# A change to a kernel

A Trainium2 kernel in raw Bass. Each change is traced through the code before it is run; then its result is given, and at the end why.

## The inputs

From the reference program:

~~~python
kernel_name = 'mk_adaln_ffn_d2_seqx_r8_0a114b'
~~~

The reference program's inputs, by name, type and shape:

~~~text
x: float32 [32, 32, 256]
cond_2048: float32 [32, 256]
L0_cond_b: float32 [256]
L0_ffn_attn_norm_w: float32 [256]
L0_ffn_q_w: float32 [2048, 256]
L0_ffn_k_w: float32 [512, 256]
L0_ffn_v_w: float32 [512, 256]
L0_ffn_o_w: float32 [256, 2048]
L0_ffn_q_norm_w: float32 [128]
L0_ffn_k_norm_w: float32 [128]
L0_ffn_ffn_norm_w: float32 [256]
L0_ffn_gate_w: float32 [8, 256]
L0_ffn_wg: float32 [8, 176, 256]
L0_ffn_wu: float32 [8, 176, 256]
L0_ffn_wd: float32 [8, 256, 176]
L1_cond_ada_w: float32 [256, 1536]
L1_cond_ada_b: float32 [1536]
L1_cond_qkv_w: float32 [256, 6144]
L1_cond_qkv_b: float32 [6144]
L1_cond_out_w: float32 [2048, 256]
L1_cond_out_b: float32 [256]
L1_cond_ffn_w1: float32 [256, 1024]
L1_cond_ffn_b1: float32 [1024]
L1_cond_ffn_w2: float32 [1024, 256]
L1_cond_ffn_b2: float32 [256]
L1_ffn_A: float32 [8, 64, 256]
L1_ffn_B: float32 [8, 256, 64]
L1_ffn_Wr: float32 [8, 256]
L1_ffn_br: float32 [8]
~~~

## The kernel

This version passes the check below. Parts that the changes do not touch are left out, as marked.

~~~python
from contextlib import ExitStack
import numpy as np
import concourse.bass as bass
from concourse import mybir
ALU = mybir.AluOpType
ACT = mybir.ActivationFunctionType
F32 = mybir.dt.float32
U32 = mybir.dt.uint32
F32R = mybir.dt.float32r
AX_X = mybir.AxisListType.X
P = 128
D = 256
DH = 128
DK = D // P
BATCH, SEQ = 32, 32
TOK = BATCH * SEQ
TILES = TOK // P
BT = P // SEQ
HQ, HKV = 16, 4
REP = HQ // HKV
BANK = 512
CHUNKS = TOK // BANK
CB = BANK // SEQ
CT = BANK // P
# ... lines 25 to 28 left out
MI = EI // P
GROUPS = HQ // 4
MLP = 4 * D
MM = MLP // P
RANK = 64
ER = NE * RANK
MR = ER // P
NADA = 6 * DK
# ... lines 37 to 41 left out
SS = 3
# ... lines 43 to 55 left out
def build_program(nc, x_tok, x_T, cond_T, cols, consts, rope_w, w_qkv0, w_o0, w_gate0, w_moe, w_ada,
                  w_attn1, w_ffn1, w_lora, w_r, out):
    with ExitStack() as ctx:
        def sb(name, shape, dt=F32):
            return ctx.enter_context(nc.sbuf_tensor(name, shape, dt))
        def sem(name):
            return ctx.enter_context(nc.semaphore(name))
# ... lines 63 to 68 left out
        ada = sb("ada", [P, NADA, BATCH])
        xT = sb("xT", [P, DK, TOK])
        yT = sb("yT", [P, DK, TOK])
# ... lines 72 to 78 left out
        strm_hi = sb("strm_hi", [P, SS, 4, P], F32R)
        strm_lo = sb("strm_lo", [P, SS, 4, P], F32R)
        raw_s = sb("raw_s", [P, SS * STREAM])
        work = sb("work", [P, 9728])
        bd = sb("bd", [P, 2, 16, BT, SEQ])
        pT = sb("pT", [P, HQ, SEQ])
        sm_s = sb("sm_s", [P, 16, SEQ])
        sm_e = sb("sm_e", [P, 16, SEQ])
# ... lines 87 to 100 left out
        ps = ctx.enter_context(nc.psum_tensor("ps", [P, 8, BANK], F32))
        comb_dram = nc.dram_tensor("comb_dram", [2, NE, TOK], F32, kind="Internal").ap()
        def c_(name, k=0, n=1):
            return col[:, COLS[name][0] + k:COLS[name][0] + k + n]
# ... lines 105 to 115 left out
        def carve(sizes):
            at, found = 0, []
# ... lines 118 to 124 left out
        PAIR = 2
# ... lines 126 to 143 left out
        qT1, kT1 = carve([4 * BANK, 4 * BANK])
        v1_ = work[:, 8 * BANK:16 * BANK]
        v1 = v1_.rearrange("p (r t n) -> p r t n", r=2, t=CT)
# ... lines 147 to 162 left out
        def flat(ap):
            return ap.rearrange("p a b -> p (a b)")
        def f32(ap):
            return ap.bitcast(F32)
        def batches(ap, n):
            return ap.rearrange("p (b l) -> p b l", b=n)
        def over(ap, n):
            return ap.unsqueeze(len(ap.shape)).broadcast_to([*ap.shape, n])
# ... lines 171 to 190 left out
        s_out1 = sem("out1")
# ... lines 192 to 202 left out
        s_piece_hi = sem("piece_hi")
        s_slice_hi = sem("slice_hi")
        s_squares = sem("squares")
        s_yrstd = sem("yrstd")
        s_s0_taken = sem("s0_taken")
# ... lines 208 to 214 stand in the diff
        s_ln2st = sem("ln2st")
        s_l2rstd = sem("l2rstd")
        s_xturn = sem("xturn")
        s_toep = sem("toep")
        s_y_act = sem("y_act")
# ... lines 220 to 242 left out
        s_xT1_copied = sem("xT1_copied")
        s_s1 = sem("s1")
        s_q1_copied = sem("q1_copied")
        s_pv1 = sem("pv1")
        s_pv1_hi = sem("pv1_hi")
        s_s1_shifted = sem("s1_shifted")
# ... lines 249 to 269 left out
        s_ada_ready = sem("ada_ready")
# ... lines 271 to 277 left out
        s_x1_ready = sem("x1_ready")
        s_z_ready = sem("z_ready")
        s_xn1_ready = sem("xn1_ready")
        s_pv1_lo = sem("pv1_lo")
# ... lines 282 to 286 left out
        s_bd1 = sem("bd1")
# ... lines 288 to 294 left out
        QK = NPROJ - 1
        ORDER = (QK - 1, *range(QK - 1), QK)
        QK_BANK = (2, 3, 0, 1, 2)
        Y_FIRST, Y_REST = slice(0, 2), slice(2, TILES)
        U = GROUPS * CHUNKS
# ... lines 300 to 303 left out
        HD = DH // 2
# ... lines 305 to 311 left out
        def parts_of(n, f):
# ... lines 313 to 315 left out
            return strm_hi[:, f % SS], strm_lo[:, f % SS]
        def conv_out(q, b, tiles):
            c, s = divmod(q, PAIR)
            rows = slice(SEQ * b, SEQ * (b + 1))
            src = ps[SEQ * q:SEQ * (q + 1), 4:8, :].rearrange("p e (i t b) -> p e i t b", i=SEQ // 2, b=BT)
            dst = hid[rows].rearrange("p t (e s i c) -> p s c e i t", e=4, s=PAIR, c=2)
            return dst[:, s, c, :, :, tiles], src[:, :, :, tiles, b]
# ... lines 323 to 328 stand in the diff
            return (s_out1, 4 * (u + 1)) if s == 3 else (s_proj1, 12 * u + 4 * (s + 1))
        @block.sync
        def _(sp):
            sp.dma_start(col[:], cols).then_inc(ld_cols, 16)
            sp.dma_start(cst[:], consts).then_inc(ld_consts, 16)
            sp.dma_start(xT[:], x_T).then_inc(ld_x, 16)
# ... lines 335 to 353 left out
            def spread(dst, layer, m, width, done_sem, s=slice(0, TOK)):
                lo, at = m * P, 0
                parts = []
                while at < P:
                    e = (lo + at) // width
                    n = min(P - at, (e + 1) * width - lo - at)
                    parts.append((e, at, n))
                    at += n
                if len(parts) == 1:
                    e, at, n = parts[0]
                    parts = [(e, 0, n // 2), (e, n // 2, n - n // 2)]
                for e, at, n in parts:
                    sp.dma_start(dst[at:at + n, :], comb_dram[layer, e:e + 1, s].broadcast_to([n, s.stop - s.start])).then_inc(done_sem, 16)
# ... lines 367 to 388 left out
            for f in range(SS, MM + MR - 1):
                sp.wait_ge(s_slice_lo, MI + f - SS + 1)
                src = w_ffn1[f] if f < MM else w_lora[f - MM]
                sp.dma_start(raw_t[:, f % SS, 0:2 * D], src).then_inc(ld_slice[f % SS], 16)
# ... lines 393 to 405 left out
        def _(pool):
            G = nc.gpsimd
            done = [0]
            def link(ins):
                done[0] += 1
                ins.then_inc(s_pool_chain, 1)
                pool.wait_ge(s_pool_chain, done[0])
            def inv_root(dst, src, n, scale, eps, done_sem):
                link(G.tensor_scalar(dst, src, scale, eps, ALU.mult, ALU.add))
                G.tensor_tensor(dst, dst, half[:, 0:n], ALU.pow).then_inc(done_sem, 1)
            def piece_lo(i, raw, slot):
                pool.wait_ge(s_piece_hi, i + 1)
                G.tensor_tensor(flat(w_lo[:, slot]), raw, flat(f32(w_hi[:, slot])),
                                ALU.subtract).then_inc(s_piece_lo, 1)
            def slice_lo(n, f, parts, last=True):
                pool.wait_ge(s_slice_hi, n + 1)
                hi, lo = parts_of(n, f)
                ins = G.tensor_tensor(flat(lo[:, 0:parts, :]), raw_t[:, f % SS, 0:parts * P],
                                      flat(f32(hi[:, 0:parts, :])), ALU.subtract)
                if last:
                    ins.then_inc(s_slice_lo, 1)
            link(G.memset(half[:], -0.5))
            pool.wait_ge(s_toep, BT)
            for i in range(NPROJ):
                piece_lo(i, raw0(i), i)
            def stats0(t):
# ... lines 432 to 435 left out
                for a, n in ((0, HKV), (HKV, HQ)):
# ... lines 437 to 440 left out
                    dst = nrt[:, t % 2, a:a + n]
                    link(G.tensor_scalar(dst, ssq[:, t % 2, a:a + n], r, r, ALU.mult, ALU.mult))
                    link(G.tensor_scalar(dst, dst, 1.0 / DH, 1e-6, ALU.mult, ALU.add))
                    link(G.tensor_tensor(dst, dst, half[:, 0:n], ALU.pow))
                    G.tensor_scalar(nrm[:, t % 2, a:a + n], dst, r, 1.0 if a == 0 else DH ** -0.5,
# ... lines 446 to 454 stand in the diff
            def moe_slice_lo(f):
                slice_lo(f, f, 4, last=False)
                G.tensor_tensor(down_lo[:, f % SS, :], raw_t[:, f % SS, 2 * D:3 * D], f32(down_hi[:, f % SS, :]),
                                ALU.subtract).then_inc(s_slice_lo, 1)
            for f in range(SS):
# ... lines 460 to 464 left out
            def mod_lo(n, t, src, done_sem):
                pool.wait_ge(s_mod_hi, n + 1)
                G.tensor_tensor(act_lo[:, :, t * P:(t + 1) * P], src.rearrange("p (m n) -> p m n", m=DK),
                                f32(act_hi[:, :, t * P:(t + 1) * P]), ALU.subtract).then_inc(done_sem, 1)
            for c in range(CHUNKS):
                for t in range(c * CT, (c + 1) * CT + 2):
# ... lines 471 to 473 left out
                    if t >= c * CT + 2:
                        mod_lo(t - 2, t - 2, mt[:, t % 2, :], s_xn1_ready)
# ... lines 476 to 493 left out
            G.tensor_tensor(flat(strm_lo[:, MM % SS, 2:4, :]), raw_t[:, 0, 2 * D:3 * D],
                            flat(f32(strm_hi[:, MM % SS, 2:4, :])), ALU.subtract).then_inc(s_slice_lo, 1)
# ... lines 496 to 498 left out
        def _(act):
            A = nc.scalar.activation
            squares = [0]
            def square(src, n, total):
                if squares[0] >= 3:
                    act.wait_ge(s_squares, squares[0] - 2)
                A(junk[:, squares[0] % 3, 0:n], src, ACT.Square, accum_out=total).then_inc(s_squares, 1)
                squares[0] += 1
            def piece_hi(i, raw_slot, slot):
                act.wait_ge(ld_piece[raw_slot], 16 * ((i - NPROJ) // RAWS + 2))
                A(flat(w_hi[:, slot]), raw_p[:, raw_slot, :], ACT.Copy).then_inc(s_piece_hi, 1)
            def slice_hi(n, f, parts, last=True):
                uses = f // SS + 1 if n < MI else (MI - 1 - f % SS) // SS + 1 + f // SS + 1
                act.wait_ge(ld_slice[f % SS], 16 * uses)
                ins = A(flat(parts_of(n, f)[0][:, 0:parts, :]), raw_t[:, f % SS, 0:parts * P], ACT.Copy)
                if last:
                    ins.then_inc(s_slice_hi, 1)
            def moe_slice_hi(f):
                slice_hi(f, f, 4, last=False)
                A(down_hi[:, f % SS, :], raw_t[:, f % SS, 2 * D:3 * D], ACT.Copy).then_inc(s_slice_hi, 1)
# ... lines 519 to 522 left out
            act.dma_start(shifts[SEQ * (BT - 1):P, 0:run - SEQ], flat_w(BT - 1, run - SEQ)).then_inc(ld_shifts, 16)
            edge_w = bass.AP(tensor=cols.tensor, offset=cols.offset + (P - 1) * NCOLS + COLS["convw"][0] + SEQ,
                             ap=[[1, SEQ], [1, SEQ]])
            act.dma_start(shifts[SEQ * (BT - 1):P, run - SEQ:run], edge_w).then_inc(ld_shifts, 16)
            def piece0_hi(i):
                act.wait_ge(ld_piece[i] if i < RAWS else ld_late[i - RAWS], 16)
                A(flat(w_hi[:, i]), raw0(i), ACT.Copy).then_inc(s_piece_hi, 1)
            def take_conv(tiles):
                for q in range(PAIR):
                    for b in range(BT):
                        A(*conv_out(q, b, tiles), ACT.Copy).then_inc(s_y_act, 1)
            def take_y(t):
                act.wait_ge(s_ytok_T, t + 1)
                for m in range(DK):
                    A(act_hi[:, m, t * P:(t + 1) * P], ps[:, Y_BANK, m * P:(m + 1) * P], ACT.Copy,
                      scale=c_("anw", m)).then_inc(s_yhi, 1)
            def square_y(t):
                square(hid[:, t, :], D, stat[:, t:t + 1])
            def exp0(t):
                act.wait_ge(s_s0_shifted, t + 1)
                A(sm_e[:], sm_s[:], ACT.Exp).then_inc(s_e0, 1)
            def take_proj(t, k):
                n = NPROJ * t + k
                act.wait_ge(s_proj0, n + 1)
                src = ps[:, k % 4, :]
                if k == NPROJ - 1:
# ... lines 549 to 551 left out
                    A(v0[:, t % 2, :], src, ACT.Copy, scale=stat[:, 8 + t:9 + t]).then_inc(s_v0_ready, 1)
# ... lines 553 to 557 left out
                A(raw[:, k, :], src, ACT.Copy).then_inc(s_raw_ready, 1)
                if k == 0 and t >= 1:
                    exp0(t - 1)
                at = 4 * k
                for h in range(4):
                    square(src[:, h * DH:(h + 1) * DH], DH, ssq[:, t % 2, at + h:at + h + 1])
            def take_qkT(t):
                if t >= 1:
                    act.wait_ge(s_s0, t)
                for k in range(QK):
                    f = QK * t + k
                    act.wait_ge(s_qkT_in_psum, f + 1)
                    A(qkT[:, k * BANK:(k + 1) * BANK], ps[:, QK_BANK[k], :], ACT.Copy).then_inc(s_qkT_copied, 1)
# ... lines 571 to 574 left out
            def take_pv0(t):
                if t >= 1:
                    act.wait_ge(s_o0_head, HQ * t)
                for b in range(BT):
                    act.wait_ge(s_pv0, BT * t + b + 1)
# ... lines 580 to 611 left out
            A(rt[:, 2], rt[:, 1], ACT.Exp).then_inc(s_gexp, 1)
            moe_slice_hi(1)
            moe_slice_hi(2)
            def hidden_hi(n):
# ... lines 616 to 618 left out
                A(hid_hi[:, n % 2, :], hm[:, n % 3, :], ACT.Copy).then_inc(s_hm_hi, 1)
            def gate(n):
# ... lines 621 to 623 left out
                A(sg[:, n % 2, :], ps[:, 4 + 2 * (n % 2), :], ACT.Silu).then_inc(s_sg_ready, 1)
# ... lines 625 to 627 left out
            for c in range(CHUNKS):
                A(cmbT[0:NE, c * BANK:(c + 1) * BANK], ps[0:NE, 2 + c, :], ACT.Copy).then_inc(s_combT_ready, 1)
# ... lines 630 to 642 left out
            def take_x1(t):
                act.wait_ge(s_zT, t + 1)
                src = ps[:, 6 + t % 2, 0:D].rearrange("p (m n) -> p m n", m=DK)
                A(xT[:, :, t * P:(t + 1) * P], src, ACT.Copy).then_inc(s_xT1_copied, 1)
            def mod_hi(n, t, src):
                act.wait_ge(s_mod, n + 1)
                A(act_hi[:, :, t * P:(t + 1) * P], src.rearrange("p (m n) -> p m n", m=DK),
                  ACT.Copy).then_inc(s_mod_hi, 1)
            def take_proj1(u):
                j = u // CHUNKS
                for k in range(12):
# ... lines 654 to 660 left out
                    src = ps[:, n % 2, :]
                    if k < 8:
                        if k == 0 and u >= 1:
                            act.wait_ge(s_s1, u)
                        dst, b = (qT1, "bq") if k < 4 else (kT1, "bk")
                        h = k % 4
                        A(dst[:, h * BANK:(h + 1) * BANK], src, ACT.Identity,
# ... lines 668 to 685 stand in the diff
            for t in range(CT + 1):
                if t < CT:
                    take_x1(t)
                if t >= 1:
                    mod_hi(t - 1, t - 1, mt[:, (t - 1) % 2, :])
            for u in range(U + 1):
                if u < U:
# ... lines 693 to 695 left out
                if u < U:
                    act.wait_ge(s_s1_shifted, u + 1)
                    A(sm_e[:], sm_s[:], ACT.Exp, scale=DH ** -0.5).then_inc(s_e1, 1)
# ... lines 699 to 701 left out
                if u < U:
# ... lines 703 to 707 left out
                if u == U - 1:
                    act.wait_ge(s_proj1, 12 * (U - 2))
                    act.wait_ge(s_out1, 4 * (U - 2))
                    for f in range(4):
                        slice_hi(MI + f, f, 4)
            for t in range(CT):
                act.wait_ge(s_x2T, t + 1)
                A(x2s[:, t, :], ps[:, 2 + t % 2, 0:D], ACT.Copy).then_inc(s_x2s_copied, 1)
            act.wait_ge(s_out1, 4 * U)
# ... lines 717 to 720 left out
            for t in range(CT, TILES):
                act.wait_ge(s_x2T, t + 1)
                A(x2s[:, t, :], ps[:, 2 + t % 2, 0:D], ACT.Copy).then_inc(s_x2s_copied, 1)
            for n, (m, c) in enumerate(FFN):
# ... lines 725 to 730 left out
                A(g32[:, n % 2, :], ps[:, 4 + n % 4, :], ACT.Gelu, bias=c_("b1", m)).then_inc(s_gelu, 1)
# ... lines 732 to 734 left out
                A(w_hi2[:, n % 4, :], g32[:, n % 2, :], ACT.Copy).then_inc(s_ghi, 1)
                if n in (4, 6):
                    slice_hi(MI + n // 2 + 4, n // 2 + 4, 4)
                if n == 8:
                    slice_hi(MI + MM, MM, 2)
                    act.wait_ge(ld_tail, 32)
                    A(flat(strm_hi[:, MM % SS, 2:4, :]), raw_t[:, 0, 2 * D:3 * D], ACT.Copy).then_inc(s_slice_hi, 1)
                if n in (10, 12):
                    slice_hi(MI + MM + n // 2 - 4, MM + n // 2 - 4, 2)
            def x4_hi(c):
                s = slice(c * BANK, (c + 1) * BANK)
                for m in range(DK):
                    act.wait_ge(s_x4_ready, DK * c + m + 1)
                    A(act_hi[:, m, s], xT[:, m, s], ACT.Copy).then_inc(s_x4_hi, 1)
            def router_exp(c):
                act.wait_ge(s_rsh, c + 1)
                A(rt[:, 2, c * CT:(c + 1) * CT], rt[:, 1, c * CT:(c + 1) * CT], ACT.Exp).then_inc(s_rexp, 1)
            def take_ups(first, end):
                for n in range(first, end):
                    act.wait_ge(s_lora_up, n + 1)
                    A(h1[:, n, :], ps[:, 4 + n % 4, :], ACT.Copy).then_inc(s_up_copied, 1)
            def take_selT(c):
                act.wait_ge(s_selT_psum, CT * (c + 1))
                A(selT[0:NE, c * BANK:(c + 1) * BANK], ps[0:NE, c, :], ACT.Copy).then_inc(s_selT_ready, 1)
# ... lines 759 to 768 left out
        def _(dve):
            done = [0]
            V = nc.vector
            def link(ins):
                done[0] += 1
                ins.then_inc(s_dve_chain, 1)
                dve.wait_ge(s_dve_chain, done[0])
# ... lines 776 to 782 left out
            for m in range(DK):
                for c in range(CHUNKS):
                    s = slice(c * BANK, (c + 1) * BANK)
                    V.transpose(yT[:, m, s], xT[:, m, s]).then_inc(s_xturn, 1)
            dve.wait_ge(ld_shifts, 16 * (BT + 1))
            every = "p i m l -> p (i m) l"
            for r in range(4):
                i = slice(r * SEQ // 4, (r + 1) * SEQ // 4)
                n = DK * SEQ // 4
                src = shifts.rearrange("p (i m l) -> p i m l", i=SEQ, m=DK)[:, i].rearrange(every)[:, :, ::-1]
                dst = toep[:, i].rearrange("p i m s l -> p (i m) s l")
# ... lines 794 to 799 left out
            def y_lo(t):
                dve.wait_ge(s_yhi, DK * (t + 1))
                s = slice(t * P, (t + 1) * P)
                for m in range(DK):
                    V.scalar_tensor_tensor(act_lo[:, m, s], ps[:, Y_BANK, m * P:(m + 1) * P], c_("anw", m),
                                           f32(act_hi[:, m, s]), ALU.mult, ALU.subtract).then_inc(s_ylo, 1)
# ... lines 806 to 816 left out
            def rope(t):
                for k in range(QK):
                    m = QK * t + k
                    at = (k + 1) % QK
                    dve.wait_ge(s_raw_ready, QK * t + at + 1)
                    src = raw[:, at, :]
# ... lines 823 to 825 left out
                    if k == QK - 1:
                        dve.wait_ge(s_nrm_ready, 2 * t + 1)
                        link(V.tensor_tensor(kn.rearrange("p (h d) -> p h d", h=4), src.rearrange("p (h d) -> p h d", h=4),
                                             over(nrm[:, t % 2, 0:HKV], DH), ALU.mult))
                        src = kn
                        i = 2
                    s4 = src.rearrange("p (h d) -> p h d", h=4)
# ... lines 833 to 835 left out
                    V.tensor_tensor(q4, s4, rep(tables[:, i, :], 4), ALU.mult)
                    link(V.tensor_tensor(r4.rearrange(halves, x=2), s4.rearrange(halves, x=2)[:, :, ::-1, :],
                                         rep(tables[:, i + 1, :], 4).rearrange(halves, x=2), ALU.mult))
                    V.tensor_tensor(q4, q4, r4, ALU.add).then_inc(s_roped, 1)
                    dve.wait_ge(s_roped, m + 1)
            def softmax_ratio(e_sem, e_count):
                dve.wait_ge(e_sem, e_count)
                link(V.tensor_reduce(sm_d[:], sm_e[:], AX_X, ALU.add))
                link(V.reciprocal(sm_r[:], sm_d[:]))
                link(V.tensor_tensor(sm_e[:], sm_e[:], over(sm_r[:], SEQ), ALU.mult))
            def softmax0_tail(t):
                softmax_ratio(s_e0, t + 1)
                if t >= 1:
                    dve.wait_ge(s_pv0, BT * t)
# ... lines 850 to 860 stand in the diff
                V.tensor_tensor(sm_s[:], ps[:, 4, :].rearrange("p (h k) -> p h k", h=HQ),
                                over(nrm[:, t % 2, HKV:HKV + HQ], SEQ), ALU.mult).then_inc(s_s0_taken, 1)
                dve.wait_ge(s_s0_taken, t + 1)
                link(V.tensor_reduce(sm_m[:], sm_s[:], AX_X, ALU.max))
                V.tensor_tensor(sm_s[:], sm_s[:], over(sm_m[:], SEQ), ALU.subtract).then_inc(s_s0_shifted, 1)
# ... lines 866 to 871 left out
            def to_h2(t):
                dve.wait_ge(s_hnT, t + 1)
                s = slice(t * P, (t + 1) * P)
                for m in range(DK):
                    V.tensor_scalar(h2[:, m, s], ps[:, t % 3, m * P:(m + 1) * P], c_("fnw", m), None,
# ... lines 877 to 879 left out
                V.tensor_tensor(act_lo[:, :, s], h2[:, :, s], f32(act_hi[:, :, s]), ALU.subtract).then_inc(s_h2_ready, 1)
            for s in range(TILES + 1):
                if s >= 1:
                    softmax0_head(s - 1)
                    if s == TILES:
                        for t in range(3):
                            norm_h(t)
                    softmax0_tail(s - 1)
                if s < TILES:
# ... lines 889 to 896 stand in the diff
                if s == TILES:
                    for t in range(TILES - 2):
                        to_h2(t)
                        if t + 3 < TILES - 1:
                            norm_h(t + 3)
                if s < TILES - 1:
                    y_lo(s + 1)
                if s >= 1:
                    dve.wait_ge(s_o0_head, HQ * s)
                    dve.wait_ge(s_squares, (4 * QK + 1) * (s - 1) + 1)
                    V.tensor_tensor(hid[:, s - 1, :], ps[:, 7, 0:D], hid[:, s - 1, :], ALU.add).then_inc(s_hid_attn, 1)
# ... lines 908 to 910 left out
            def shifted(logits, bias, g=slice(0, TILES)):
                src = logits
                if bias is not None:
                    link(V.tensor_tensor(rt[:, 0, g], logits, rep(bias, g.stop - g.start), ALU.add))
                    src = rt[:, 0, g]
                link(V.tensor_reduce(bst[:, g, 0], src, AX_X, ALU.max))
                return V.tensor_tensor(rt[:, 1, g], src, over(bst[:, g, 0], NE), ALU.subtract)
            def probs(g=slice(0, TILES)):
                link(V.tensor_reduce(bst[:, g, 1], rt[:, 2, g], AX_X, ALU.add))
                link(V.reciprocal(bst[:, g, 2], bst[:, g, 1]))
                link(V.tensor_tensor(rt[:, 3, g], rt[:, 2, g], over(bst[:, g, 2], NE), ALU.mult))
                for t in range(g.start, g.stop):
                    ins = V.max(rt[:, 4, t, :], rt[:, 3, t, :])
                link(ins)
                for t in range(g.start, g.stop):
                    ins = V.max_index(ridx[:, t, :], rt[:, 4, t, :], rt[:, 3, t, :])
                link(ins)
                link(V.tensor_copy(rt[:, 5, g], ridx[:, g]))
            def one_hot(dst, k, g=slice(0, TILES)):
# ... lines 930 to 942 left out
            V.tensor_tensor(rt[:, 9], rt[:, 7], rt[:, 8], ALU.add).then_inc(s_comb, 1)
            def weigh(n):
# ... lines 945 to 952 left out
                V.tensor_tensor(hid_lo[:, n % 2, :], hm[:, n % 3, :], f32(hid_hi[:, n % 2, :]),
                                ALU.subtract).then_inc(s_hm_ready, 1)
# ... lines 955 to 965 left out
            def residual1(a):
# ... lines 967 to 970 left out
                V.tensor_tensor(xres[:, t2, :], xres[:, t2, :], hid[:, t2, :], ALU.add).then_inc(s_x1_ready, 1)
            def ln_stats(src, t, done_sem):
                link(V.bn_stats(bst[:, t, 0:6], src))
                V.bn_aggr(bst[:, t, 6:8], bst[:, t, 0:6]).then_inc(done_sem, 1)
            def ln_apply(dst, src, t, r, done_sem):
                V.tensor_scalar(dst, src, bst[:, t, 6:7], stat[:, r + t:r + t + 1], ALU.subtract,
                                ALU.mult).then_inc(done_sem, 1)
            def modulate(src, n, t, dst, ring, scale, shift, done_sem):
                four = "p (m b l) -> p m b l"
                b4 = slice(BT * t, BT * (t + 1))
                m4 = dst.rearrange(four, m=DK, b=BT)
                if t >= ring:
                    dve.wait_ge(done_sem, t - ring + 1)
                link(V.tensor_tensor(m4, src.rearrange(four, m=DK, b=BT),
                                     over(ada[:, scale * DK:(scale + 1) * DK, b4], SEQ), ALU.mult))
                V.tensor_tensor(m4, m4, over(ada[:, shift * DK:(shift + 1) * DK, b4], SEQ), ALU.add).then_inc(s_mod, 1)
            def ln1(tiles):
                a = tiles[0]
                for t in range(a, a + CT + 2):
                    if t < a + CT:
                        if t % 2 == 0:
                            residual1(t // 2)
                        dve.wait_ge(s_x1_ready, t // 2 + 1)
# ... lines 994 to 998 left out
                        ln_apply(z[:, (t - 1) % 2, :], xres[:, t - 1, :], t - 1, 32, s_z_ready)
                    if t >= a + 2:
                        dve.wait_ge(s_zT, t - 1)
                        modulate(ps[:, 4 + t % 2, 0:D], t - 2, t - 2, mt[:, t % 2, :], 2, 1, 0, s_xn1_ready)
            ln1(range(0, CT))
# ... lines 1004 to 1018 stand in the diff
                for m in range(DK):
                    dst, src = yT[:, m, c * BANK:(c + 1) * BANK], ps[:, 6 + m, :]
                    if j == 0:
                        ins = V.tensor_copy(dst, src)
# ... lines 1023 to 1032 stand in the diff
                dve.wait_ge(s_xT1_copied, TILES)
                for m in ms:
                    gated(yT[:, m, c * BANK:(c + 1) * BANK], 2, "outb", c, m).then_inc(s_x2_ready, 1)
            def hidden_lo(n):
                dve.wait_ge(s_ghi, n + 1)
                V.tensor_tensor(w_lo2[:, n % 4, :], g32[:, n % 2, :], f32(w_hi2[:, n % 4, :]),
                                ALU.subtract).then_inc(s_glo, 1)
# ... lines 1040 to 1056 left out
            for u in range(U + 1):
                if u >= 1:
                    low_heads(u - 1, (0, 1))
                if u == U:
                    residual2(0, (0,))
                if u < U:
                    softmax1_head(u)
                if u >= 1:
                    low_heads(u - 1, (2,))
                if u == U:
                    residual2(0, (1,))
# ... lines 1068 to 1075 stand in the diff
                if u >= 1:
                    add_out(u - 1)
            residual2(1, range(DK))
            norm2(1)
            for n in range(2, NF):
                hidden_lo(n)
            def router1(c):
                g = slice(c * CT, (c + 1) * CT)
                dve.wait_ge(s_rlog, CT * (c + 1))
                shifted(ps[:, c, 0:CT * NE].rearrange("p (t e) -> p t e", t=CT), c_("br", 0, NE), g).then_inc(s_rsh, 1)
# ... lines 1086 to 1088 left out
                V.scalar_tensor_tensor(rt[:, 9, g], rt[:, 7, g], 1.0 / RANK, over(rt[:, 4, g, 0], NE), ALU.mult,
                                       ALU.mult).then_inc(s_wsel, 1)
            dve.wait_ge(s_x2_ready, DK * CHUNKS)
            for c in range(CHUNKS):
                s = slice(c * BANK, (c + 1) * BANK)
# ... lines 1094 to 1098 left out
                for m in range(DK):
                    dve.wait_ge(s_x4_hi, DK * c + m + 1)
                    V.tensor_tensor(act_lo[:, m, s], xT[:, m, s], f32(act_hi[:, m, s]),
                                    ALU.subtract).then_inc(s_x4_split, 1)
            router1(1)
            def add_lora(c):
                dve.wait_ge(s_hmk_used, MR * (c + 1))
                for a in range(c * CT // 2, (c + 1) * CT // 2):
                    t2 = slice(2 * a, 2 * a + 2)
                    V.tensor_tensor(xres[:, t2, :], ps[:, (a + 2) % 4, :].rearrange("p (b n) -> p b n", b=2),
                                    xres[:, t2, :], ALU.add).then_inc(s_y_ready, 1)
# ... lines 1110 to 1120 left out
        def _(pe):
            mm = nc.tensor.matmul
# ... lines 1123 to 1133 left out
            for m in range(DK):
                for g in range(PAIR):
                    for r in range(2):
                        at = r * BANK // 2
                        for q in range(2 * PAIR):
                            c, s = divmod(q, PAIR)
                            pick = ident.rearrange("p (g s i c) -> p g s c i", g=PAIR, s=PAIR, c=2)[:, g, s, c]
                            dst = ps[SEQ * q:SEQ * (q + 1), 4 + PAIR * m + g, at:at + BANK // 2]
# ... lines 1142 to 1144 left out
            for i in range(SEQ):
# ... lines 1146 to 1148 left out
                for m in range(DK):
                    for g in range(PAIR):
                        rows = slice(2 * SEQ * g, 2 * SEQ * (g + 1))
                        at = i // 2 * BATCH
# ... lines 1153 to 1156 left out
            def conv_taken(rounds):
                pe.wait_ge(s_y_act, PAIR * BT * rounds)
                pe.wait_ge(s_y_dve, PAIR * BT * rounds)
# ... lines 1160 to 1194 left out
            def scores0(t):
                if t == 0:
                    pe.wait_ge(s_ada_ready, 1)
                    pe.wait_ge(s_mask_ready, 2)
                if t >= 1:
                    pe.wait_ge(s_s0_taken, t)
                    pe.wait_ge(s_pv0_copied, BT * t)
# ... lines 1202 to 1211 left out
            def pv0(t):
# ... lines 1213 to 1216 left out
                for j in range(HKV):
                    for b in range(BT):
                        rows = slice(SEQ * b, SEQ * (b + 1))
# ... lines 1220 to 1225 left out
            def oproj(t):
                pe.wait_ge(s_pv0_copied, BT * (t + 1))
# ... lines 1228 to 1255 left out
            for s in range(TILES + 1):
                if s < TILES:
                    proj(s, range(NPROJ - 2 if s >= 1 else NPROJ))
                if s == 0:
# ... lines 1260 to 1265 left out
                    last.then_inc(s_ada_mm, 1)
# ... lines 1267 to 1292 left out
            def halves(slice_parts, part, s):
                hi, lo = slice_parts
# ... lines 1295 to 1332 left out
            def turn_z(t):
                pe.wait_ge(s_z_ready, t + 1)
                if t >= 2:
                    pe.wait_ge(s_mod, t - 1)
                    pe.wait_ge(s_xT1_copied, t - 1)
# ... lines 1338 to 1341 left out
                last.then_inc(s_zT, 1)
            def proj1(u):
                j, c = divmod(u, CHUNKS)
                s = slice(c * BANK, (c + 1) * BANK)
                pe.wait_ge(s_xn1_ready, CT * (c + 1))
# ... lines 1347 to 1357 stand in the diff
                        h = slice((k % 4) * DH, (k % 4 + 1) * DH)
                        terms = [(w_hi[:, w, m, h], w_lo[:, w, m, h], act_hi[:, m, s], act_lo[:, m, s]) for m in range(DK)]
                    else:
                        t = tokens(c * CT + k - 8)
# ... lines 1362 to 1388 stand in the diff
                i = 4 * (u // CHUNKS) + 3
                w = i % WSLOTS
                pe.wait_ge(s_pv1_lo, n + 1)
                if h == 0:
                    pe.wait_ge(s_piece_lo, NPROJ + i + 1)
                    if u >= 1:
                        pe.wait_ge(s_acc1, DK * u)
                for m in range(DK):
                    at = (h % 2) * D + m * P
                    last = split_mm(ps[:, 6 + m, :], [(w_hi[:, w, h // 2, at:at + P], w_lo[:, w, h // 2, at:at + P],
                                                       flat(strm_hi[:, n % SS]), flat(strm_lo[:, n % SS]))],
                                    start=(h == 0), stop=(h == 3))
                last.then_inc(s_out1, 1)
            def turn_x2(c):
                pe.wait_ge(s_x2_ready, DK * (c + 1))
                for t in range(c * CT, (c + 1) * CT):
                    if t >= 2:
                        pe.wait_ge(s_x2s_copied, t - 1)
                    if t in (4, 5):
                        pe.wait_ge(s_mod, TILES + t - 1)
                    for m in range(DK):
                        last = nc.tensor.transpose(ps[:, 2 + t % 2, m * P:(m + 1) * P], xT[:, m, tokens(t)], ident)
                    last.then_inc(s_x2T, 1)
# ... lines 1412 to 1427 left out
            pe.wait_ge(s_x1_ready, 1)
            for t in range(CT):
                keep_warm((14, 14, 6, 14)[t], 0)
                turn_z(t)
            keep_warm(16, 0)
            pe.wait_ge(s_x1_ready, 2)
# ... lines 1434 to 1461 stand in the diff
                keep_warm((4, 8, 8, 18)[t], 5)
            def ffn_up(n):
                m, c = FFN[n]
                s = slice(c * BANK, (c + 1) * BANK)
                if c == 0:
# ... lines 1467 to 1471 left out
            def ffn_down(n):
                m, c = FFN[n]
                pe.wait_ge(s_glo, n + 1)
                hi, lo = parts_of(MI + m, m)
                for d in range(DK):
                    last = split_mm(ps[:, 2 * c + d, :], [(hi[:, DK + d, :], lo[:, DK + d, :],
# ... lines 1478 to 1480 left out
            for n in range(NF + 2):
                if n == 3:
                    ffn_down(1)
                if n == 2:
                    pe.wait_ge(s_acc1, DK * U)
                if n < NF:
                    ffn_up(n)
                if n == 0:
                    keep_warm(14, 1)
                    turn_x2(1)
# ... lines 1491 to 1509 left out
            def lora_up(n):
# ... lines 1511 to 1518 left out
                f, part = (MM, DK) if m == MR - 1 else (MM + m, 0)
                split_mm(ps[:, 4 + n % 4, :], halves(parts_of(MI + f, f), part, s)).then_inc(s_lora_up, 1)
            def lora_down(n):
                m, c = LORA[n]
                pe.wait_ge(s_hmk_ready, n + 1)
                rows = raw_t[:, 1, 2 * D:3 * D] if m == MR - 1 else raw_t[:, (MM + m) % SS, D:2 * D]
# ... lines 1525 to 1555 left out
        np.tile(causal, (BT, 1)), np.tile(np.arange(NE), (P, 1))], axis=1).astype(np.float32)
def kernel(**inputs):
# ... lines 1558 to 1562 left out
    turn = np.roll(np.arange(DH), -(DH // 2))
# ... lines 1564 to 1604 left out
~~~

## The check

Each version is built for the chip and then run in the instruction-level simulator with its race detector on. The run must end, and the outputs must be finite and agree with the reference within bounds. A version can fail by a data race, a semaphore race, a deadlock, NaN or inf, wrong values, a read of memory that it has not written, or a refusal by the build. The simulator fills memory that was never written with NaN and refuses most reads of bytes that still belong to an earlier tile.

## Change 1, to the kernel above

~~~diff
--- before.py
+++ after.py
@@ -208,7 +208,6 @@
         s_roped = sem("roped")
         s_nrm_ready = sem("nrm_ready")
         s_ada_mm = sem("ada_mm")
-        s_bd_zero = sem("bd_zero")
         s_frstd = sem("frstd")
         s_lnst = sem("lnst")
         s_lrstd = sem("lrstd")
@@ -323,6 +322,12 @@
         def raw0(i):
             return raw_p[:, i, :] if i < RAWS else raw_x[:, i - RAWS, :]
         Y_BANK = 3
+        def heads_out(u, h):
+            n = 4 * u + h
+            at = (h // 2) * D
+            src = ps[:, 2 + 2 * (h % 2):4 + 2 * (h % 2), at:at + D]
+            hi, lo = (flat(w[:, n % SS]).rearrange("p (i n) -> p i n", i=2) for w in (strm_hi, strm_lo))
+            return src, hi, lo
         def piece_free(i):
             j, s = divmod(i - WSLOTS, 4)
             u = CHUNKS * j + CHUNKS - 1
@@ -446,9 +451,6 @@
                                     ALU.mult, ALU.mult).then_inc(s_nrm_ready, 1)
             for t in range(TILES):
                 stats0(t)
-                if t == 0:
-                    pool.wait_ge(s_ada_mm, 1)
-                    G.memset(bd[:], 0.0).then_inc(s_bd_zero, 1)
             for t, n in ((0, TILES - 1), (TILES - 1, 1)):
                 pool.wait_ge(s_squares, (4 * QK + 1) * TILES + t + n)
                 inv_root(stat[:, 24 + t:24 + t + n], stat[:, 16 + t:16 + t + n], n, 1.0 / D, 1e-6, s_frstd)
@@ -668,18 +670,20 @@
                           bias=c_(b, 4 * j + h)).then_inc(s_q1_copied, 1)
                     else:
                         if k == 8 and u >= 2:
-                            act.wait_ge(s_pv1, 4 * (u - 1))
+                            act.wait_ge(s_pv1, 2 * (u - 1))
                         A(v1[:, u % 2, k - 8, :], src, ACT.Copy).then_inc(s_q1_copied, 1)
                 if u == 0:
                     mod_hi(TILES - 1, TILES - 1, mt[:, 1, :])
             def take_pv1(u, heads):
                 for h in heads:
                     n = 4 * u + h
-                    act.wait_ge(s_pv1, n + 1)
+                    act.wait_ge(s_pv1, 2 * (u + 1))
                     if n >= SS:
                         act.wait_ge(s_out1, n - SS + 1)
-                    A(flat(strm_hi[:, n % SS]), ps[:, 4 + n % 2, :], ACT.Identity,
-                      bias=c_("bv", 4 * (u // CHUNKS) + h)).then_inc(s_pv1_hi, 1)
+                    if h >= 2:
+                        act.wait_ge(s_pv1_lo, n - 1)
+                    src, hi, _ = heads_out(u, h)
+                    A(hi, src, ACT.Identity, bias=c_("bv", 4 * (u // CHUNKS) + h)).then_inc(s_pv1_hi, 1)
             act.wait_ge(s_hm_used, NM)
             for i in range(RAWS, WSLOTS):
                 piece_hi(NPROJ + i, i % RAWS, i)
@@ -850,11 +854,9 @@
                 V.transpose(flat(pT[:]), flat(sm_e[:])).then_inc(s_bd0, 1)
             def softmax1_tail(u):
                 softmax_ratio(s_e1, u + 1)
-                if u >= 2:
-                    dve.wait_ge(s_pv1, 4 * (u - 1))
-                for b in range(BT):
-                    rows = slice(SEQ * b, SEQ * (b + 1))
-                    V.transpose(bd[rows, u % 2, :, b, :], sm_e[rows]).then_inc(s_bd1, 1)
+                if u >= 1:
+                    dve.wait_ge(s_pv1, 2 * u)
+                V.transpose(flat(pT[:]), flat(sm_e[:])).then_inc(s_bd1, 1)
             def softmax0_head(t):
                 dve.wait_ge(s_nrm_ready, 2 * t + 2)
                 dve.wait_ge(s_s0, t + 1)
@@ -889,8 +891,14 @@
                     rope(s)
                 if s == 0:
                     dve.wait_ge(s_ada_mm, 1)
-                    V.tensor_tensor(ada[:], ps[:, 4, 0:NADA * BATCH].rearrange("p (n b) -> p n b", n=NADA),
-                                    over(c_("adab", 0, NADA), BATCH), ALU.add).then_inc(s_ada_ready, 1)
+                    link(V.tensor_tensor(ada[:], ps[:, 4, 0:NADA * BATCH].rearrange("p (n b) -> p n b", n=NADA),
+                                         over(c_("adab", 0, NADA), BATCH), ALU.add))
+                    for m in range(DK):
+                        n = 2 * DK + m
+                        src = ps[:, 4, n * BATCH:(n + 1) * BATCH].rearrange("p (c a i) -> p c i a", c=CHUNKS, i=2)
+                        dst = ada[:, n, :].rearrange("p (c i a) -> p c i a", c=CHUNKS, i=2)
+                        ins = V.tensor_scalar(dst, src, c_("adab", n), None, ALU.add)
+                    ins.then_inc(s_ada_ready, 1)
                     dve.wait_ge(s_ada_ready, 1)
                     for i in (DK, 4 * DK):
                         link(V.tensor_scalar(ada[:, i:i + DK, :], ada[:, i:i + DK, :], 1.0, None, ALU.add))
@@ -1004,15 +1012,16 @@
             ln1(range(CT, TILES))
             def softmax1_head(u):
                 dve.wait_ge(s_s1, u + 1)
-                s4 = ps[:, 2, :].rearrange("p (h k) -> p h k", h=16)
+                s4 = ps[:, 0, :].rearrange("p (h k) -> p h k", h=16)
                 link(V.tensor_reduce(sm_m[:], s4, AX_X, ALU.max))
                 V.tensor_tensor(sm_s[:], s4, over(sm_m[:], SEQ), ALU.subtract).then_inc(s_s1_shifted, 1)
             def low_heads(u, heads):
                 for h in heads:
                     n = 4 * u + h
                     dve.wait_ge(s_pv1_hi, n + 1)
-                    V.scalar_tensor_tensor(flat(strm_lo[:, n % SS]), ps[:, 4 + n % 2, :], c_("bv", 4 * (u // CHUNKS) + h),
-                                           flat(f32(strm_hi[:, n % SS])), ALU.add, ALU.subtract).then_inc(s_pv1_lo, 1)
+                    src, hi, lo = heads_out(u, h)
+                    V.scalar_tensor_tensor(lo, src, c_("bv", 4 * (u // CHUNKS) + h), f32(hi), ALU.add,
+                                           ALU.subtract).then_inc(s_pv1_lo, 1)
             def add_out(u):
                 j, c = divmod(u, CHUNKS)
                 dve.wait_ge(s_out1, 4 * (u + 1))
@@ -1023,10 +1032,15 @@
                     else:
                         ins = V.tensor_tensor(dst, src, dst, ALU.add)
                     ins.then_inc(s_acc1, 1)
+            def halved(ap):
+                return ap.rearrange("p (a i q) -> p i a q", i=2, q=SEQ)
             def gated(acc, gate, bias, c, m):
                 s = slice(c * BANK, (c + 1) * BANK)
                 link(V.scalar_tensor_tensor(batches(yT[:, m, s], CB), batches(acc, CB), c_(bias, m),
                                             over(ada[:, gate * DK + m, CB * c:CB * (c + 1)], SEQ), ALU.add, ALU.mult))
+                if gate == 2:
+                    part = yT[:, m, s].rearrange("p (i a q) -> p i a q", i=2, q=SEQ)
+                    return V.tensor_tensor(halved(xT[:, m, s]), halved(xT[:, m, s]), part, ALU.add)
                 return V.tensor_tensor(xT[:, m, s], xT[:, m, s], yT[:, m, s], ALU.add)
             def residual2(c, ms):
                 dve.wait_ge(s_acc1, DK * (U - CHUNKS + c + 1))
@@ -1068,8 +1082,6 @@
                 if u >= 1:
                     low_heads(u - 1, (3,))
                 if u < U:
-                    if u == 0:
-                        dve.wait_ge(s_bd_zero, 1)
                     softmax1_tail(u)
                 if u == U:
                     norm2(0)
@@ -1347,11 +1359,15 @@
                 for k in range(12):
                     if u == 0 and k in Z_BEHIND:
                         turn_z(CT + Z_BEHIND.index(k))
+                    if k >= 10 and u >= 1:
+                        pv1(u - 1, k - 10)
                     n = 12 * u + k
                     i = 4 * j + k // 4
                     w = i % WSLOTS
                     if k % 4 == 0:
                         pe.wait_ge(s_piece_lo, NPROJ + i + 1)
+                    if k == 0 and u >= 1:
+                        pe.wait_ge(s_s1_shifted, u)
                     if n >= 2:
                         pe.wait_ge(s_q1_copied, n - 1)
                     if k < 8:
@@ -1362,27 +1378,37 @@
                         terms = [(act_hi[:, m, t], act_lo[:, m, t], w_hi[:, w, m, :], w_lo[:, w, m, :]) for m in range(DK)]
                     split_mm(ps[:, n % 2, :], terms).then_inc(s_proj1, 1)
             def scores1(u):
-                pe.wait_ge(s_q1_copied, 12 * u + 8)
-                if u >= 1:
-                    pe.wait_ge(s_s1_shifted, u)
+                pe.wait_ge(s_q1_copied, 12 * u + 11)
                 for h in range(4):
                     for t in range(CT):
                         for b in range(BT):
                             q = h * BANK + t * P + b * SEQ
                             k = 4 * h + t
-                            last = mm(ps[b * SEQ:(b + 1) * SEQ, 2, k * SEQ:(k + 1) * SEQ], qT1[:, q:q + SEQ],
+                            last = mm(ps[b * SEQ:(b + 1) * SEQ, 0, k * SEQ:(k + 1) * SEQ], qT1[:, q:q + SEQ],
                                       kT1[:, q:q + SEQ], start=True, stop=True)
                 last.then_inc(s_s1, 1)
-            def pv1(u, h):
-                n = 4 * u + h
-                if h == 0:
+            def pv1(u, turn):
+                if turn == 1:
+                    pe.wait_ge(s_pv1, 2 * u + 1)
+                else:
+                    if u == 0:
+                        pe.wait_ge(s_xn1_ready, TILES)
+                        pe.wait_ge(s_xT1_copied, TILES)
+                        pe.wait_ge(s_x1_ready, 4)
                     pe.wait_ge(s_q1_copied, 12 * (u + 1))
-                    pe.wait_ge(s_bd1, BT * (u + 1))
-                if n >= 2:
-                    pe.wait_ge(s_pv1_lo, n - 1)
-                for t in range(CT):
-                    last = mm(ps[:, 4 + n % 2, t * P:(t + 1) * P], v1[:, u % 2, t, h * DH:(h + 1) * DH],
-                              bd[:, u % 2, 4 * h + t].rearrange("p b q -> p (b q)"), start=True, stop=True)
+                    pe.wait_ge(s_bd1, u + 1)
+                    if u >= 1:
+                        pe.wait_ge(s_pv1_lo, 4 * u)
+                for pair in range(2):
+                    for t in range(CT):
+                        for b in range(BT):
+                            odd_head = (b // 2 + turn) % 2
+                            h = 2 * pair + odd_head
+                            rows = slice(SEQ * b, SEQ * (b + 1))
+                            at = pair * D + t * 2 * SEQ + (b // 2) * SEQ
+                            last = mm(ps[:, 2 + 2 * odd_head + b % 2, at:at + SEQ],
+                                      v1[rows, u % 2, t, h * DH:(h + 1) * DH], pT[rows, 4 * h + t, :],
+                                      start=True, stop=True)
                 last.then_inc(s_pv1, 1)
             def out1(u, h):
                 n = 4 * u + h
@@ -1434,28 +1460,19 @@
             for u in range(U + 1):
                 if u < U:
                     proj1(u)
-                if u == 1:
-                    pe.wait_ge(s_xn1_ready, TILES)
-                    pe.wait_ge(s_xT1_copied, TILES)
                 if u == U:
                     keep_warm(22, 3)
-                if u >= 1:
                     pv1(u - 1, 0)
                     pv1(u - 1, 1)
                 if u < U:
-                    if u == 0:
-                        pe.wait_ge(s_x1_ready, 4)
                     scores1(u)
                 if u >= 1:
-                    out1(u - 1, 0)
-                    pv1(u - 1, 2)
-                    out1(u - 1, 1)
-                    pv1(u - 1, 3)
-                    out1(u - 1, 2)
-                    if u == U:
-                        pe.wait_ge(s_s1_shifted, U)
-                        turn_x2(0)
-                    out1(u - 1, 3)
+                    for h in range(4):
+                        if u == U and h == 3:
+                            pe.wait_ge(s_s1_shifted, U)
+                            pe.wait_ge(s_pv1_lo, 4 * U)
+                            turn_x2(0)
+                        out1(u - 1, h)
             pe.wait_ge(s_q1_copied, 12 * U)
             for t in range(CT):
                 turn_z2((t,))
~~~

### Trace

1. Hunks in order (U = 8, CT = BT = 4, SS = 3).
- `s_bd_zero` is removed.
- `heads_out`: head h reads banks 2-3 (even h) or 4-5 (odd h), columns `(h//2)*256` onward.
- Pool: the `bd` memset and its `s_ada_mm` wait go.
- ACT: `s_pv1` counts 2 per unit; `take_pv1` gains an `s_pv1_lo` wait.
- `softmax1_tail`: one transpose into `pT`, `s_bd1` 1 per unit.
- `ada` rows 4 and 5 are rewritten in permuted batch order.
- `softmax1_head` reads bank 0; `low_heads` uses `heads_out`.
- `gated` with gate 2 adds through `halved`.
- The DVE wait on `s_bd_zero` goes.
- `proj1` embeds `pv1(u-1, 0/1)` at k = 10, 11 and waits `s_s1_shifted` at k = 0.
- `scores1` writes bank 0; `pv1` becomes 32-row matmuls into banks 2-5.
- The PE main loop is reordered.

2. Bank 0, shared by `proj1` and `scores1`. The last even n of unit u is 12u+10, whose copy raises `s_q1_copied` to 12u+11, exactly what `scores1` waits for (11, 47, 95 for u = 0, 3, 7). The k = 11 copy reads bank 1. Can `proj1(u+1)` overwrite the scores early? Its k = 0 waits `s_s1_shifted >= u+1`, raised by the subtraction, the last DVE read of bank 0. After u = 7, `pe.wait_ge(s_s1_shifted, U)` stands before `turn_x2(0)`.

3. Row tiles in `pv1`. The Trainium skill, "PSUM — Partial Sum Buffer", warns that different row tiles must not write one bank at the same time. The bank is `2 + 2*odd_head + b%2`. Turn 0: b = 0..3 go to banks 2, 3, 4, 5. Turn 1: banks 4, 5, 2, 3. Within a turn each row tile owns its bank. Between turns `pe.wait_ge(s_pv1, 2*u+1)` waits on the increment attached to turn 0's last matmul, and matmuls complete in program order. The next unit's turn 0 waits `s_pv1_lo >= 4u`, which follows `s_pv1 >= 2u` through ACT.

4. Operands. `v1[rows]` is [32, 128] and `pT[rows, 4h+t]` is [32, 32]; both start at partition 32b, and the output is [128, 32] inside one bank. Starts 0/32/64/96 are the legal tile positions. Every matmul is `start=True, stop=True`, so cleared written-bits lose no partial sum. The 32×32 block transpose gives `pT[32b+k, j, q] = sm_e[32b+q, j, k]` with j = 4h+t, the index `scores1` uses.

5. Coverage and order. For head 0, bank 2 gets b = 0 (turn 0) at t*64 and b = 2 (turn 1) at t*64+32; bank 3 gets b = 1 and b = 3. All 256 columns of both banks are written before `s_pv1 >= 2(u+1)` passes. With i = b%2 and a = 2t + b//2, the stream order is (i a q). The true token is t*128 + b*32 + q = a*64 + i*32 + q, that is (a i q). So `yT` holds (i a q), and `halved(xT)` against `part` pairs equal (i, a, q).

6. Gate. Rows n = 2*DK + m = 4, 5 equal `gate*DK + m` for gate 2. The source (c a i) is the natural batch order, the destination (c i a) is what `batches(yT, 16)` walks. The bias `adab[n]` is the same. The +1 loop touches rows 2-3 and 8-9 only. `link` orders the full write before the rewrites. The skill's PSUM page gives VectorE a strict FIFO queue; `s_ada_ready` sits on the last of the three reads of bank 4 and still counts 1. One PSUM input, three free dimensions: legal.

7. ACT against DVE on banks 2-5. Heads 0 and 2 share banks 2-3 at different columns, which would still collide. ACT on h = 2 (n = 4u+2) waits `s_pv1_lo >= 4u+1`, the DVE read of h = 0; h = 3 waits 4u+2, the read of h = 1. DVE on n waits `s_pv1_hi >= n+1`. Only neighbouring heads overlap, and they use opposite bank pairs.

8. `pT` and `v1`. `softmax1_tail(u)` waits `s_pv1 >= 2u`, both turns of unit u-1. At u = 0 layer 0's `pv0` reads precede the `s_s1` increment on PE, which reaches DVE through the `s_s1` wait in `softmax1_head`. `v1[u%2]` is rewritten after `s_pv1 >= 2(u-1)`, unit u-2 complete; `pv1(u-1)` reads the other slot after `s_q1_copied >= 12u`.

9. Moved waits. `s_xn1_ready >= 8`, `s_xT1_copied >= 8` and `s_x1_ready >= 4` now stand in `pv1(0, 0)`, ahead of the first writes to banks 2-5 and of `out1(0, 0)` on banks 6-7. `scores1(0)` loses `s_x1_ready >= 4` but uses bank 0, which `proj1(0)` has just written and ACT has emptied. The banks that `residual1` reads are left out.

10. Removed memset. Both uses of `s_bd_zero` go with it, and no printed line reads `bd` afterwards. The following `stats0(1)` writes `nrt` and `nrm`, which bear no printed relation to the `ada` matmuls.

11. Deadlock, middle trip u = 3. PE at k = 0 needs `softmax1_head(2)`, behind `low_heads(1, (0,1))`, fed by `pv1(1)` inside `proj1(2)`. At k = 10 it needs `s_bd1 >= 3` and `s_pv1_lo >= 8`. `low_heads(1, (3,))` needs ACT n = 7, which waits `s_out1 >= 5` (`out1(1, 0)`, issued in trip 2) and `s_pv1_lo >= 6`. `softmax1_tail(2)` needs the exp of unit 2 and `s_pv1 >= 4`. All come from PE work of trip 2. The exact places of the `take_pv1` calls are left out; their new `s_pv1` wait is met before `proj1(u)` ends, earlier than before.

12. Last trip, u = 8. `keep_warm(22, 3)` is defined in lines left out. If 3 is its bank, the last readers are heads 0 and 2 of unit 6; `out1(6, 3)` has waited `s_pv1_lo >= 28`, so they are done, and `pv1(7)` writes afterwards. `turn_x2(0)` writes banks 2-3 after `s_pv1_lo >= 32`. That count needs ACT n = 31, waiting `s_out1 >= 29` and `s_pv1_lo >= 30`, both reachable before h = 3. `s_x2_ready >= 2` comes from `residual2(0, ...)`, needing `s_acc1 >= 14`, met by `add_out(6)`.

13. Weighing. No fault follows from the printed lines: counts agree, the permutation is undone consistently, and no cycle appears. The riskiest new access is the swap of row tiles over banks 2-5 between the turns, closed by `pe.wait_ge(s_pv1, 2 * u + 1)`; next is `turn_x2(0)` on banks 2-3, closed by `pe.wait_ge(s_pv1_lo, 4 * U)`. The unseen `keep_warm` just ahead of `pv1(7, 0)` is the open point. The version is expected to pass.

Verdict before the run: it passes the check (chance of passing: 80 in 100).

### Result

The version passed the check.

## Why change 1 passed

A near version failed with a data race:

~~~text
PsumBankConflict: PSUM bank conflict (core 0): PE WRITE(ps) and the earlier PE WRITE(ps) both use PSUM bank 4, partitions 0-31, and nothing orders them: the earlier instruction is PE instruction #2381 and engine PE is only synchronized with PE instructions through #2366. PSUM collision: two Tensor Engine matmuls from different row tiles (stationary operands at SBUF partitions 64 and 0, tiling mode 32x128) write the same PSUM bank quadrant (partitions 0-127 and 0-127) without ordering. The PE array runs different row tiles of one tiling mode concurrently; on trn2 this is NRT error 1004 (PSUM_COLLISION) at 4 or more fp32 columns per matmul and silently wrong sums at 1-2 columns.
[cut]
~~~

From that version to this one (the hunks that bear on the fault; 3 others are left out):

~~~diff
--- before.py
+++ after.py
@@ -1358,6 +1360,6 @@
                     if u == 0 and k in Z_BEHIND:
                         turn_z(CT + Z_BEHIND.index(k))
-                    if k == 11 and u >= 1:
-                        pv1(u - 1)
+                    if k >= 10 and u >= 1:
+                        pv1(u - 1, k - 10)
                     n = 12 * u + k
                     i = 4 * j + k // 4
@@ -1386,24 +1388,26 @@
                                       kT1[:, q:q + SEQ], start=True, stop=True)
                 last.then_inc(s_s1, 1)
-            def pv1(u):
-                if u == 0:
-                    pe.wait_ge(s_xn1_ready, TILES)
-                    pe.wait_ge(s_xT1_copied, TILES)
-                    pe.wait_ge(s_x1_ready, 4)
-                pe.wait_ge(s_q1_copied, 12 * (u + 1))
-                pe.wait_ge(s_bd1, u + 1)
-                if u >= 1:
-                    pe.wait_ge(s_pv1_lo, 4 * u)
+            def pv1(u, turn):
+                if turn == 1:
+                    pe.wait_ge(s_pv1, 2 * u + 1)
+                else:
+                    if u == 0:
+                        pe.wait_ge(s_xn1_ready, TILES)
+                        pe.wait_ge(s_xT1_copied, TILES)
+                        pe.wait_ge(s_x1_ready, 4)
+                    pe.wait_ge(s_q1_copied, 12 * (u + 1))
+                    pe.wait_ge(s_bd1, u + 1)
+                    if u >= 1:
+                        pe.wait_ge(s_pv1_lo, 4 * u)
                 for pair in range(2):
                     for t in range(CT):
-                        for turn in range(2):
-                            for b in range(BT):
-                                odd_head = (b // 2 + turn) % 2
-                                h = 2 * pair + odd_head
-                                rows = slice(SEQ * b, SEQ * (b + 1))
-                                at = pair * D + t * 2 * SEQ + (b // 2) * SEQ
-                                last = mm(ps[:, 2 + 2 * odd_head + b % 2, at:at + SEQ],
-                                          v1[rows, u % 2, t, h * DH:(h + 1) * DH], pT[rows, 4 * h + t, :],
-                                          start=True, stop=True)
+                        for b in range(BT):
+                            odd_head = (b // 2 + turn) % 2
+                            h = 2 * pair + odd_head
+                            rows = slice(SEQ * b, SEQ * (b + 1))
+                            at = pair * D + t * 2 * SEQ + (b // 2) * SEQ
+                            last = mm(ps[:, 2 + 2 * odd_head + b % 2, at:at + SEQ],
+                                      v1[rows, u % 2, t, h * DH:(h + 1) * DH], pT[rows, 4 * h + t, :],
+                                      start=True, stop=True)
                 last.then_inc(s_pv1, 1)
             def out1(u, h):
@@ -1459,5 +1463,6 @@
                 if u == U:
                     keep_warm(22, 3)
-                    pv1(u - 1)
+                    pv1(u - 1, 0)
+                    pv1(u - 1, 1)
                 if u < U:
                     scores1(u)
~~~

The riskiest place is `pv1`, whose 32-row matmuls write bank `2 + 2 * odd_head + b % 2`. Turn 0 sends b = 0..3 to banks 2, 3, 4, 5 and turn 1 to banks 4, 5, 2, 3, so each bank is written by two row tiles per unit.

The rule comes from the Trainium skill, "PSUM — Partial Sum Buffer", and the message agrees with it: writes from different row tiles of one tiling mode into one bank quadrant need synchronisation by software, and queue order does not provide it.

The near version ran `for turn in range(2):` inside the t loop with no wait. Row tile b = 2 (partition 64) wrote bank 4 in turn 0, and two matmuls later b = 0 (partition 0) wrote bank 4 in turn 1. That matches the message's bank 4 and partitions 64 and 0. Each matmul writes 32 columns, in the range where the message gives error 1004.

This version makes each turn its own call, so within a call each row tile keeps one bank. `pe.wait_ge(s_pv1, 2 * u + 1)` holds turn 1 until turn 0's last matmul has completed. `pe.wait_ge(s_pv1_lo, 4 * u)` covers the swap back at the next unit. Behaviour on a chip: not run.

The trace in hindsight. Step 3 decided it: it listed the banks of both turns and closed the swap with `pe.wait_ge(s_pv1, 2 * u + 1)`, the wait that the near version lacked.

Several steps rested on left-out lines, among them step 8 (the `pv0` reads of `pT`), step 9 (the banks of `residual1`), step 10 (whether a left-out line reads `bd`), step 11 (where `take_pv1` is called) and step 12, which guessed that the 3 in `keep_warm(22, 3)` is a bank. The pass settles these for the simulator only: no race, deadlock or wrong value came from them. It does not show what the 3 means.

To carry over. When a change splits a matmul into 32-row tiles, list for each PSUM bank which row tiles write it and in what order. Wherever a bank passes from one row tile to another of the same tiling mode, look for an explicit PE drain or a PE wait on a semaphore raised by a matmul at or after the earlier write, or raised by an engine that has itself waited, directly or through another engine, for such a matmul.
